# A change to a kernel

A Trainium2 kernel in raw Bass. Each change is traced through the code before it is run; then its result is given, and at the end why.

## The inputs

The reference program's inputs, by name, type and shape:

~~~text
L0_attn_a_x: float32 [4, 1024, 128]
L0_attn_a_Wk: float32 [128, 128]
L0_attn_a_Wq: float32 [128, 128]
L0_attn_a_Wv: float32 [128, 128]
L0_attn_a_Wo: float32 [128, 128]
L0_attn_a_bo: float32 [128]
L0_attn_a_kln_w: float32 [8]
L0_attn_a_kln_b: float32 [8]
L0_attn_a_qln_w: float32 [8]
L0_attn_a_qln_b: float32 [8]
L0_attn_b_ternary_factor_u: float32 [1024, 128]
L0_attn_b_ternary_factor_v: float32 [1024, 128]
L0_ffn_ln1_g: float32 [128]
L0_ffn_ln1_b: float32 [128]
L0_ffn_attn_w: float32 [128, 128]
L0_ffn_ln2_g: float32 [128]
L0_ffn_ln2_b: float32 [128]
L0_ffn_gate_w: float32 [8, 128]
L0_ffn_gate_proj: float32 [8, 512, 128]
L0_ffn_up_proj: float32 [8, 512, 128]
L0_ffn_down_proj: float32 [8, 128, 512]
~~~

## The kernel

This version passes the check below. Parts that the changes do not touch are left out, as marked.

~~~python
from contextlib import ExitStack
import concourse.bass as bass
from concourse import mybir
F32 = mybir.dt.float32
F32R = mybir.dt.float32r
BF16 = mybir.dt.bfloat16
U32 = mybir.dt.uint32
I32 = mybir.dt.int32
ALU = mybir.AluOpType
ACT = mybir.ActivationFunctionType
AX = mybir.AxisListType
P = 128
BATCH, SEQ, DIM = 4, 1024, 128
TILES = SEQ // P
ALL = BATCH * TILES
HALF = 512
EPS = 1e-5
HEADS, HD = 16, 8
GROUP = 4
GROUPS = HEADS // GROUP
# ... lines 21 to 29 left out
UNROLL = 8
HALVES = 2
HALF_NB = -(-(TOP * ALL // HALVES + EXPERTS - 1) // UNROLL) * UNROLL
NB = HALVES * HALF_NB
# ... lines 34 to 40 left out
    def __init__(self, eng, sem, base=0):
        self.eng, self.sem, self.base, self.n = eng, sem, base, 0
# ... lines 43 to 46 left out
def row_moments(dve, link, stats, mean, spread, work, tiles, spread_twice=None):
# ... lines 48 to 89 left out
def setup_phase(nc, d, k):
    with ExitStack() as ctx, ExitStack() as phase:
        def sb(name, shape, dt=F32):
            return ctx.enter_context(nc.sbuf_tensor(name, shape, dt))
        sems = []
        def sem(name):
            sems.append(ctx.enter_context(nc.semaphore(name)))
            return sems[-1]
# ... lines 98 to 137 left out
        def _(pool):
# ... lines 139 to 152 left out
            pool.memset(k["k_st"][:, :, :, :], 0.0).then_inc(apart_zero, 1)
# ... lines 154 to 156 left out
        def _(dve):
# ... lines 158 to 162 left out
            dve.memset(k["q_st"][:, :, :, :], 0.0)
# ... lines 164 to 196 left out
        phase.close()
        clear_semaphores(nc, sems)
def attention_phase(nc, d, k):
    RINGS = 6
    HALVES_OF = 2
# ... lines 202 to 208 stand in the diff
        def sb(name, shape, dt=F32):
            return ctx.enter_context(nc.sbuf_tensor(name, shape, dt))
        sems = []
        def sem(name):
            sems.append(ctx.enter_context(nc.semaphore(name)))
            return sems[-1]
        stats, mean, spread, work, dev, rstd = (sb(n, [P, TILES, 6] if n == "a_stats" else [P, TILES]) for n in
# ... lines 216 to 218 left out
        qk = sb("a_qk", [P, TILES, 2, HEADS, HD])
        qk_sq = sb("a_qk_sq", [P, 2, TILES, HEADS, HD])
        prob = [sb(f"a_prob{i}", [P, GROUP, SEQ]) for i in range(2)]
# ... lines 222 to 224 left out
        v1, q_st, k_st = k["v1"], k["q_st"], k["k_st"]
        qT, kT, qmT = ([sb(f"a_{n}{i}", [P, SEQ], F32R) for i in range(2)] for n in ("qT", "kT", "qmT"))
        maxima = sb("a_maxima", [P, TILES, GROUP, 2])
        oT = sb("a_oT", [P, SEQ])
        o_den = sb("a_o_den", [P, TILES, GROUP])
# ... lines 230 to 236 left out
        banks = [ctx.enter_context(nc.psum_tensor(f"a_bank{i}", [P, HALF], F32)) for i in range(RINGS)]
        o_acc = ctx.enter_context(nc.psum_tensor("a_o_acc", [P, SEQ], F32))
        x_in, rows_clear, link_sem, var_ready, dev_ready, z_ready, stack_ready, shift_ready = (
            sem(n) for n in ("a_x_in", "a_rows_clear", "a_link", "a_var_ready", "a_dev_ready", "a_z_ready", "a_stack_ready", "a_shift_ready"))
        squares_ready, rstd_ready, scaled_done, affine_done, v_ready = (
# ... lines 242 to 247 stand in the diff
        def heads_in(width):
            return min(GROUP, HALF // width) if HALF % width == 0 else 1
        def score_units():
            def one(j, q0, q1):
                step = heads_in(q1 - q0)
                return [(j, h, step, q0, q1) for h in range(0, GROUP, step)]
            for j in range(2):
                yield from one(j, j * P, HALF)
            for j in range(2):
                yield from one(j, HALF, SEQ)
            for j in range(2, TILES):
                lo = j * P
                for q0, q1 in ((lo, HALF), (HALF, SEQ)) if lo < HALF else ((lo, SEQ),):
                    yield from one(j, q0, q1)
        def max_units():
            for qt in range(TILES):
                w = (qt + 1) * P
                for part, (k0, k1) in enumerate(((0, min(w, HALF)), (HALF, w)) if w > HALF else ((0, w),)):
                    step = heads_in(k1 - k0) if qt else 2
                    for h in range(0, GROUP, step):
                        yield qt, h, step, k0, k1, k1 == w, part
        SCORES, MAXES = list(score_units()), list(max_units())
        assert len(SCORES) == SCORE_UNITS and len(MAXES) == MAX_UNITS
        LAST_OF = [max(i for i, s in enumerate(SCORES) if s[0] == j) for j in range(TILES)]
        DIAGONAL = {max(i for i, s in enumerate(SCORES) if s[0] == j and s[3] == j * P): j for j in range(TILES)}
        FIRST_HIGH = min(i for i, s in enumerate(SCORES) if s[3] == HALF)
# ... lines 274 to 291 stand in the diff
                        yield "empty_out", 0
                if follows and begin <= i <= end:
                    upto = -(-MAX_UNITS * (i - begin + 1) // (end - begin + 1))
                    for n in range(made, upto):
                        yield "max", n
                        if n == MAXES_LOW - 1:
                            yield "shift", 0
                    made = upto
                    if i == end:
                        yield "shift", 1
                if i > LAST_OF[0] and i in LAST_OF:
                    yield "weigh", LAST_OF.index(i) - 1
                for step in [s for s, at in enumerate(PLACE) if at == i]:
                    if prev and step == 9:
                        for n in range(HALVES_OF):
                            yield "turn_out", n
                    if prev and g == 0 and step in (13, 17):
                        for n in range(HALVES_OF):
                            yield ("turn_tokens", "project_out")[step == 17], n
                    if prep and g == 1:
                        if step < 3:
                            yield ("token_stats", "token_dev", "token_norm")[step], 0
                        if step in (6, 7):
                            yield "turn_z", step - 6
# ... lines 316 to 328 stand in the diff
                        yield "turn_low", 0
        def opening():
            for n in range(MAX_UNITS):
                yield "max", n
                if n == MAXES_LOW - 1:
                    yield "shift", 0
            yield "turn_low", 0
            yield "shift", 1
        class Units:
            def __init__(self, b, made):
                self.b, self.n = b, made - 1
            def next(self):
                self.n += 1
                return banks[self.n % RINGS]
            def wait_empty(self, eng, *emptied):
                latest = {n % RINGS: n for n in sorted((*emptied, self.n - RINGS)) if n >= 0}
                for n in latest.values():
                    self.wait_emptied(eng, n)
            def wait_full(self, eng):
                eng.wait_ge(unit_full, self.b * UNITS_BATCH + self.n + 1)
            def wait_emptied(self, eng, n):
# ... lines 350 to 356 stand in the diff
            return bank[:, 0:heads * width].rearrange("p (i w) -> p i w", w=width)
        def half_of(tile, n):
            return tile[:, n * HALF:(n + 1) * HALF]
        @block.sync
        def _(sp):
            for nb in range(1, BATCH):
                sp.dma_start(k["x"][:, nb * TILES * DIM:(nb + 1) * TILES * DIM].rearrange("p (n e) -> p n e", e=DIM),
                             d["x"][nb].rearrange("(n p) e -> p n e", p=P)).then_inc(x_in, 16)
            def clear_sent(name):
# ... lines 366 to 396 stand in the diff
            def turn_tiles(u, src, tiles, *made):
                out = u.next()
                u.wait_empty(pe, *made)
                for i, t in enumerate(tiles):
                    mm = pe.transpose(out[:, i * P:(i + 1) * P], src(t), k["ident"][:, :])
                mm.then_inc(unit_full, 1)
                return u.n
            def heads_of(stack, g):
                return lambda t: stack[:, t, g * GROUP:(g + 1) * GROUP, :].rearrange("p h s -> p (h s)")
            def tiles_of(n):
                return range(n * HALF_T, (n + 1) * HALF_T)
            def turn_z(u, nb, tiles):
                pe.wait_ge(z_ready, nb + 1)
                return turn_tiles(u, lambda t: z[:, t, :], tiles)
            def project(u, t, z_made=()):
# ... lines 412 to 420 stand in the diff
                u.wait_empty(pe, *stacks)
                if n == 0:
                    pe.wait_ge(k_spread, 16 * GROUP * (G + 1))
                for i in range(heads):
                    mm = pe.matmul(out[:, i, :], qT[g % 2][:, qt * P:(qt + 1) * P], k_apart[g % 2][:, h + i, k0:k1], start=True, stop=not masked)
# ... lines 426 to 428 left out
            def turn_shifted(u, G, g, n):
                pe.wait_ge(shift_ready, HALVES_OF * G + n + 1)
                return turn_tiles(u, heads_of(q_st, g), tiles_of(n))
# ... lines 432 to 438 left out
            def weigh(u, b, g, j, made):
                G = GROUPS * b + g
                u.wait_emptied(pe, made)
                pe.wait_ge(kept, TILES * G + j + 1)
                if j == 0:
                    if not (isinstance(G, int) and G == 0):
                        pe.wait_ge(o_free, G)
# ... lines 446 to 448 left out
                for q0, q1 in ((lo, max(lo, HALF)), (max(lo, HALF), SEQ)):
                    if q0 == q1:
                        continue
                    for h in range(GROUP):
                        mm = pe.matmul(o_acc[h * STACK:(h + 1) * STACK, q0:q1], v1[:, j, g * GROUP + h, :],
# ... lines 454 to 457 left out
            def turn_out(u, G, n):
                pe.wait_ge(o_free, G + 1)
                return turn_tiles(u, lambda t: oT[:, t * P:(t + 1) * P], tiles_of(n))
            def turn_tokens(u, n, normed):
                return turn_tiles(u, lambda t: o_tok[:, t, :, :].rearrange("p h s -> p (h s)"), tiles_of(n), normed)
            def project_out(u, n, turned):
                out = u.next()
                u.wait_empty(pe, turned)
                for i, t in enumerate(tiles_of(n)):
                    mm = pe.matmul(out[:, i * P:(i + 1) * P], o_tokT[:, t * P:(t + 1) * P], k["w_o"][:, :], start=True, stop=True)
                mm.then_inc(unit_full, 1)
            def group(u, b, g, prev, prep, follows, shifted, high=None):
                G, nb = GROUPS * b + g, (b + 1 if g == GROUPS - 1 else b)
                ahead, last_of_prev = (g + 1) % GROUPS, u.n
                score_made, stacks, z_made, normed, turned, shifted_high = {}, [], [], [], [], high
                for what, n in sequence(g, prev, prep, follows):
# ... lines 474 to 481 stand in the diff
                        shifted = turn_shifted(u, G + 1, ahead, 0)
                    elif what == "turn_high":
                        shifted_high = turn_shifted(u, G, g, 1)
                    elif what == "weigh":
                        if n == TILES - 1:
                            weigh(u, b - 1 if g == 0 else b, (g - 1) % GROUPS, n, last_of_prev)
                        else:
                            weigh(u, b, g, n, score_made[n])
                    elif what == "turn_out":
                        normed.append(turn_out(u, G - 1, n))
                    elif what == "turn_tokens":
                        turned.append(turn_tokens(u, n, normed[n]))
                    elif what == "project_out":
                        project_out(u, n, turned[n])
                    elif what == "turn_z":
                        z_made.append(turn_z(u, b + 1, tiles_of(n)))
                    elif what == "project":
                        project(u, n, z_made if n == 0 else ())
                return shifted
            u = Units(0, 0)
# ... lines 502 to 508 stand in the diff
                elif what == "turn_low":
                    shifted = turn_shifted(u, 0, 0, 0)
            high = turn_shifted(u, 0, 0, 1)
            shifted = group(u, 0, 0, False, False, True, shifted, high)
            since = u.n - shifted
            for b in range(BATCH - 1):
                u = Units(b, UNITS_BEFORE)
                shifted = u.n - since
                for g in (1, 2, 3):
                    shifted = group(u, b, g, True, True, True, shifted)
                shifted = group(u, b + 1, 0, True, True, True, shifted)
                assert u.n - shifted == since
                assert u.n + 1 == UNITS_BEFORE + UNITS_BATCH, (u.n + 1, UNITS_BEFORE + UNITS_BATCH)
            b, u = BATCH - 1, Units(BATCH - 1, UNITS_BEFORE)
            shifted = u.n - since
            for g in (1, 2, 3):
                shifted = group(u, b, g, True, False, g < GROUPS - 1, shifted)
            weigh(u, b, GROUPS - 1, TILES - 1, u.n)
            normed = [turn_out(u, GROUPS * BATCH - 1, n) for n in range(HALVES_OF)]
            turned = [turn_tokens(u, n, normed[n]) for n in range(HALVES_OF)]
            for n in range(HALVES_OF):
                project_out(u, n, turned[n])
        @block.scalar
        def _(act):
            def token_dev(nb):
                act.wait_ge(var_ready, 2 * nb + 1)
                act.activation(dev[:, :], spread[:, :], ACT.Sqrt).then_inc(dev_ready, 1)
            def first_head_dev():
                act.wait_ge(first_var, 1)
                act.activation(qk_dev[:, :, :, 0:GROUP], qk_var[:, :, :, 0:GROUP], ACT.Sqrt).then_inc(first_dev, 1)
            def head_dev(nb, heads=slice(0, HEADS)):
                act.wait_ge(var_ready, 2 * nb + 2)
# ... lines 541 to 545 left out
            def projected(u, t):
                src = u.next()
                u.wait_full(act)
                act.copy(qk[:, t, :, :, :].rearrange("p a h s -> p (a h s)"), src[:, 0:2 * DIM])
                act.copy(v_next[:, t, :, :].rearrange("p h s -> p (h s)"), src[:, 2 * DIM:3 * DIM]).then_inc(u.free(), 1)
                return u.n
            def values(u, made):
                for n in made:
                    u.wait_emptied(act, n)
                act.copy(v1[:, :, :, 0:HD], v_next[:, :, :, :]).then_inc(v_ready, 1)
            def empty(u, dst):
                src = u.next()
                u.wait_full(act)
                act.copy(dst, src[:, :]).then_inc(u.free(), 1)
            def weights(u, n):
                j, h, heads, q0, q1 = SCORES[n]
                src = by_head(u.next(), q1 - q0, heads)
                u.wait_full(act)
                act.activation(prob[j % 2][:, h:h + heads, q0:q1], src, ACT.Exp).then_inc(u.free(), 1)
            def empty_out(G):
# ... lines 566 to 572 stand in the diff
                    elif what == "turn_low":
                        empty(u, half_of(qmT[ahead % 2], 0))
                    elif what == "empty_out":
                        empty_out(G - 1)
                        if g == 0:
                            values(u, projects)
                    elif what == "turn_tokens":
                        empty(u, half_of(o_tokT, n))
                    elif what == "turn_z":
# ... lines 582 to 589 stand in the diff
                        head_dev(b + 1)
                return projects
            u = Units(0, 0)
            token_dev(0)
            for tiles in OPENING_TILES:
                empty_z(u, tiles)
            made = [projected(u, t) for t in range(TILES)]
            first_head_dev()
            values(u, made[-RINGS:])
            for i in range(4):
                empty(u, half_of((kT, qT)[i // HALVES_OF][0], i % HALVES_OF))
            head_dev(0, slice(GROUP, HEADS))
            u.n += MAX_UNITS
            for n in range(HALVES_OF):
                empty(u, half_of(qmT[0], n))
            group(u, 0, 0, False, False, True)
            for b in range(BATCH - 1):
                u = Units(b, UNITS_BEFORE)
                made = group(u, b, 1, True, True, True)
                for g in (2, 3):
                    group(u, b, g, True, True, True)
                group(u, b + 1, 0, True, True, True, made[-RINGS:])
            b, u = BATCH - 1, Units(BATCH - 1, UNITS_BEFORE)
            for g in (1, 2, 3):
                group(u, b, g, True, False, g < GROUPS - 1)
            empty_out(GROUPS * BATCH - 1)
            act.wait_ge(half_var, 1)
            half_deviations(act, k, 0).then_inc(half_dev, 1)
            u.n += HALVES_OF
            for n in range(HALVES_OF):
                empty(u, half_of(o_tokT, n))
        @block.gpsimd
        def _(pool):
            def square(nb, a, heads=slice(0, HEADS)):
                one = qk[:, :, a, heads, :]
                pool.tensor_tensor(qk_sq[:, a, :, heads, :], one, one, ALU.mult).then_inc(squares_ready, 1)
            def affine(nb, a, heads=slice(0, HEADS)):
                one = qk[:, :, a, heads, :]
                rows = [P, TILES, heads.stop - heads.start, HD]
                pool.wait_ge(rstd_ready, nb + 1)
                pool.tensor_tensor(one, one, qk_rstd[:, a, :, heads].unsqueeze(3).broadcast_to(rows), ALU.mult).then_inc(scaled_done, 1)
                for i in range(2):
# ... lines 632 to 650 stand in the diff
                mine = prob[j % 2][:, :, j * P:(j + 1) * P]
                pool.affine_select(out=mine, in_=mine, compare_op=ALU.is_ge, fill=0.0, base=0, pattern=[[0, GROUP], [1, P]],
                                   channel_multiplier=-1).then_inc(kept, 1)
            def group(u, b, g, prev, prep, follows, projects=()):
                G = GROUPS * b + g
                for what, n in sequence(g, prev, prep, follows):
                    if what == "score":
# ... lines 658 to 664 stand in the diff
                        projects = (*projects, u.n)
                    elif what == "square":
                        if n:
                            for made in projects[-RINGS:]:
                                u.wait_emptied(pool, made)
# ... lines 670 to 677 stand in the diff
                u.wait_emptied(pool, made)
            for a in (1, 0):
                square(0, a, slice(GROUP, HEADS))
# ... lines 681 to 687 stand in the diff
                u = Units(b, UNITS_BEFORE)
                made = group(u, b, 1, True, True, True)
                group(u, b, 2, True, True, True, made)
                group(u, b, 3, True, True, True)
                group(u, b + 1, 0, True, True, True)
            b, u = BATCH - 1, Units(BATCH - 1, UNITS_BEFORE)
            for g in (1, 2, 3):
                group(u, b, g, True, False, g < GROUPS - 1)
        @block.vector
        def _(dve):
            flat_stats = k["stats"][:, :, :].rearrange("p t s -> p (t s)")
            def x_tile(nb, t):
                return k["x"][:, ds((nb * TILES + t) * DIM, DIM)]
            def token_stats(link, nb):
                if not (isinstance(nb, int) and nb == 0):
                    dve.wait_ge(x_in, 16 * (BATCH - 1))
                for t in range(TILES):
                    ins = dve.bn_stats(stats[:, t, :], x_tile(nb, t))
                link(ins)
                row_moments(dve, link, stats, mean[:, :], spread[:, :], work[:, :], TILES).then_inc(var_ready, 1)
            def token_norm(link, nb):
                dve.wait_ge(dev_ready, 2 * nb + 1)
                link(dve.reciprocal(rstd[:, :], dev[:, :]))
                for t in range(TILES):
                    ins = dve.tensor_scalar(z[:, t, :], x_tile(nb, t), mean[:, t:t + 1], rstd[:, t:t + 1], ALU.subtract, ALU.mult)
                ins.then_inc(z_ready, 1)
            def square_sums(link, nb, heads=slice(0, HEADS)):
                dve.wait_ge(squares_ready, 2 * nb + 2)
# ... lines 716 to 720 left out
            def head_rstd(nb, heads=slice(0, HEADS)):
                dve.wait_ge(dev_ready, 2 * nb + 2)
                dve.reciprocal(qk_rstd[:, :, :, heads], qk_dev[:, :, :, heads]).then_inc(rstd_ready, 1)
            def first_group(u, link):
                heads = slice(0, GROUP)
                rows = [P, TILES, GROUP, HD]
                for made in range(3 + TILES - RINGS, 3 + TILES):
                    u.wait_emptied(dve, made)
                for a in range(2):
                    one = qk[:, :, a, heads, :]
# ... lines 731 to 739 left out
                for a in range(2):
                    one = qk[:, :, a, heads, :]
                    ins = dve.tensor_tensor(one, one, qk_rstd[:, a, :, heads].unsqueeze(3).broadcast_to(rows), ALU.mult)
                link(ins)
                for i in range(2):
                    for a in range(2):
                        one = qk[:, :, a, heads, :]
# ... lines 747 to 749 left out
            def stack_first(link):
                heads = slice(0, GROUP)
                key, query = qk[:, :, 1, heads, :], qk[:, :, 0, heads, :]
                ks, qs = k_st[:, :, heads, :], q_st[:, :, heads, :]
                dve.tensor_copy(ks[:, :, :, 0:HD].bitcast(F32R), key)
# ... lines 755 to 763 stand in the diff
                u.wait_full(dve)
                dve.tensor_reduce(maxima[:, qt, h:h + heads, part], src, AX.X, ALU.max).then_inc(u.free(), 1)
                return u.n
            def shift(u, link, g, n, made):
                u.wait_emptied(dve, made)
                mine, heads = slice(n * HALF_T, (n + 1) * HALF_T), slice(g * GROUP, (g + 1) * GROUP)
                if n:
                    link(dve.tensor_tensor(maxima[:, mine, :, 0], maxima[:, mine, :, 0], maxima[:, mine, :, 1], ALU.max))
                hi, lo = q_st[:, mine, heads, 3 * HD], q_st[:, mine, heads, 3 * HD + 1]
                link(dve.tensor_scalar(hi.bitcast(F32R), maxima[:, mine, :, 0], -1.0, None, ALU.mult))
                dve.scalar_tensor_tensor(out=lo.bitcast(F32R), in0=maxima[:, mine, :, 0], scalar=-1.0, in1=hi,
                                         op0=ALU.mult, op1=ALU.subtract).then_inc(shift_ready, 1)
            def normalise(u, link, g, n):
                src = u.next()
                u.wait_full(dve)
                mine = slice(n * HALF_T, (n + 1) * HALF_T)
                o = src[:, :].rearrange("p (t h s) -> p t h s", t=HALF_T, s=STACK)
                link(dve.reciprocal(o_den[:, mine, :], o[:, :, :, HD]))
                dve.tensor_tensor(o_tok[:, mine, g * GROUP:(g + 1) * GROUP, :], o[:, :, :, 0:HD],
                                  o_den[:, mine, :].unsqueeze(3).broadcast_to([P, HALF_T, GROUP, HD]), ALU.mult).then_inc(u.free(), 1)
# ... lines 784 to 790 left out
            def add_x(u, link, b, made):
                for n in made:
# ... lines 793 to 797 left out
                    ins = dve.bn_stats(flat_stats[:, ds((b * TILES + t) * 6, 6)], x_tile(b, t))
                if b == BATCH // HALVES - 1 and n == TILES // 2 - 1:
                    ins.then_inc(half_stats, 1)
            def keep_turned(u, dst):
                src = u.next()
# ... lines 803 to 814 stand in the diff
                        shift(u, link, ahead, n, made)
                    elif what == "turn_out":
                        normalise(u, link, (g - 1) % GROUPS, n)
                    elif what == "project_out":
                        projected.append(add_out(u, link, b - 1, n))
                    elif what == "add_x":
# ... lines 821 to 827 stand in the diff
                    elif what == "token_norm":
                        token_norm(link, b + 1)
                    elif what == "square_sums":
                        square_sums(link, b + 1)
                    elif what == "head_rstd":
                        head_rstd(b + 1)
# ... lines 834 to 839 left out
            square_sums(link, 0, slice(GROUP, HEADS))
            head_rstd(0, slice(GROUP, HEADS))
            u.n += 4
            for what, n in opening():
                if what == "max":
                    made = maxima_unit(u, n)
                elif what == "shift":
                    shift(u, link, 0, n, made)
# ... lines 848 to 850 left out
            group(u, link, 0, 0, False, False, True)
            before = link.n
            for b in range(BATCH - 1):
                link, u = Link(dve, link_sem, before + b * LINKS_BATCH), Units(b, UNITS_BEFORE)
                for g in (1, 2, 3):
                    group(u, link, b, g, True, True, True)
                group(u, link, b + 1, 0, True, True, True)
                assert link.n == LINKS_BATCH, link.n
            b = BATCH - 1
            link, u = Link(dve, link_sem, before + b * LINKS_BATCH), Units(b, UNITS_BEFORE)
            for g in (1, 2, 3):
                group(u, link, b, g, True, False, g < GROUPS - 1)
            dve.wait_ge(half_stats, 1)
            half_moments(dve, link, k, 0).then_inc(half_var, 1)
            for n in range(HALVES_OF):
# ... lines 866 to 872 left out
def moe_phase(nc, d, k, name, first_time, out_dram=None):
# ... lines 874 to 885 left out
    with ExitStack() as ctx, ExitStack() as phase:
        def sb(n, shape, dt=F32):
            return ctx.enter_context(nc.sbuf_tensor(f"{name}_{n}", shape, dt))
        sems = []
        def sem(n):
            sems.append(ctx.enter_context(nc.semaphore(f"{name}_{n}")))
            return sems[-1]
        def pair(n):
            return [ctx.enter_context(nc.psum_tensor(f"{name}_{n}{i}", [P, HALF], F32)) for i in range(2)]
# ... lines 895 to 1072 left out
        def _(pe):
# ... lines 1074 to 1188 left out
            end = (NB // UNROLL, 0)
# ... lines 1190 to 1281 left out
        def _(pool):
# ... lines 1283 to 1286 left out
            def centre(g):
# ... lines 1288 to 1290 left out
                pool.tensor_tensor(by_tile(h, g), by_tile(k["x"], g), over_row(k["x_mean"][:, mine]), ALU.subtract).then_inc(y_part, 1)
# ... lines 1292 to 1325 left out
        def _(dve):
# ... lines 1327 to 1338 left out
            def weight_low(c):
                e, mat, cols = chunk(c)
                dve.wait_ge(weight_hi, c - DOWNS + 1)
                dve.tensor_tensor(w_lo[mat][:, cols], out[c % 2][:, :], w_hi[mat][:, cols].bitcast(F32), ALU.subtract).then_inc(weight_free, 1)
# ... lines 1343 to 1440 left out
            dve.tensor_tensor(second[:, :], second[:, :], best[:, :], ALU.subtract).then_inc(gap_ready, 1)
# ... lines 1442 to 1446 left out
            def rows_in(b, fresh):
# ... lines 1448 to 1456 left out
                dve.tensor_tensor(t_lo[p][:, :], t32[p][:, :], t_hi[p][:, :].bitcast(F32), ALU.subtract).then_inc(t_lo_ready, 1)
# ... lines 1458 to 1509 left out
def message_phase(nc, k):
# ... lines 1511 to 1517 left out
    with ExitStack() as ctx, ExitStack() as phase:
        def sb(n, shape, dt=F32):
            return ctx.enter_context(nc.sbuf_tensor(f"m_{n}", shape, dt))
        sems = []
        def sem(n):
            sems.append(ctx.enter_context(nc.semaphore(f"m_{n}")))
            return sems[-1]
        def ps(n, width):
            return ctx.enter_context(nc.psum_tensor(f"m_{n}", [P, width], F32))
        mean, spread, work, dev, rstd = (sb(n, [P, ALL]) for n in ("mean", "spread", "work", "dev", "rstd"))
# ... lines 1528 to 1621 left out
        def _(pe):
            def turn_z(b):
# ... lines 1624 to 1745 left out
        def _(act):
            def deviation(i):
                mine = slice(i * LATE, (i + 1) * LATE)
                act.wait_ge(var_ready, i + 1)
                act.activation(dev[:, mine], spread[:, mine], ACT.Sqrt).then_inc(dev_ready, 1)
# ... lines 1751 to 1811 left out
        def _(pool):
            def low_factors(m, p):
                pool.wait_ge(uv_taken, 2 * m + 2)
                pool.tensor_tensor(own_lo[p][:, :], uv32[:, :], own_hi[p][:, :].bitcast(F32), ALU.subtract).then_inc(lo_ready, 1)
            def message_weights(n, c):
# ... lines 1817 to 1823 left out
                pool.tensor_tensor(fin_lo[:, :, :], fin_w[:, :, :], fin_hi[:, :, :].bitcast(F32), ALU.subtract).then_inc(fin_w_ready, 1)
# ... lines 1825 to 1834 left out
        def _(dve):
            flat_stats = k["stats"][:, :, :].rearrange("p t s -> p (t s)")
            link = Link(dve, link_sem)
            def moments(i):
                mine = slice(i * LATE, (i + 1) * LATE)
                row_moments(dve, link, k["stats"][:, mine, :], mean[:, mine], spread[:, mine], work[:, mine], LATE).then_inc(var_ready, 1)
# ... lines 1841 to 1873 left out
            def low_z(b):
                for i in range(2):
                    dve.wait_ge(zT_high, 2 * b + i + 1)
                    dve.tensor_tensor(permuted(zT_lo[:, :], i), natural(unit[i][:, :]), permuted(zT_hi[:, :].bitcast(F32), i),
                                      ALU.subtract).then_inc(zT_ready, 1)
            def weights(m, c, p):
# ... lines 1880 to 1884 left out
                dve.tensor_tensor(w_lo[p][:, :], src, w_hi[p][:, :].bitcast(F32), ALU.subtract).then_inc(w_ready, 1)
# ... lines 1886 to 1891 left out
            def empty_targets(n):
                dve.wait_ge(v2_high, n + 1)
                dve.tensor_tensor(v2T_lo[:, :], v2_ps[:, :], v2T_hi[:, :].bitcast(F32), ALU.subtract).then_inc(v2_taken, 1)
            def empty_sources(n, g):
                dve.wait_ge(v1_high, 2 * n + g + 1)
                cols = slice(g * 2 * P, (g + 1) * 2 * P)
                dve.tensor_tensor(v1T_lo[:, cols], v1_ps[:, cols], v1T_hi[:, cols].bitcast(F32), ALU.subtract).then_inc(v1_taken, 1)
# ... lines 1899 to 2026 left out
~~~

## The check

Each version is built for the chip and then run in the instruction-level simulator with its race detector on. The run must end, and the outputs must be finite and agree with the reference within bounds. A version can fail by a data race, a semaphore race, a deadlock, NaN or inf, wrong values, a read of memory that it has not written, or a refusal by the build. The simulator fills memory that was never written with NaN and refuses most reads of bytes that still belong to an earlier tile.

## Change 1, to the kernel above

~~~diff
--- before.py
+++ after.py
@@ -202,7 +202,7 @@
     HALF_T = TILES // HALVES_OF
     SCORE_UNITS, MAX_UNITS = 38, 39
     UNITS_AHEAD = 3 + TILES + 4 + MAX_UNITS + 2
-    UNITS_BEFORE = UNITS_AHEAD + SCORE_UNITS + MAX_UNITS + 4 + 1
+    UNITS_BEFORE = UNITS_AHEAD + SCORE_UNITS + MAX_UNITS + 4 + 1 + 2
     UNITS_BATCH = GROUPS * (SCORE_UNITS + MAX_UNITS + 4 + 2 + 2) + 2 + TILES + 2 + 2
     LINKS_BATCH = 30
     with ExitStack() as ctx, ExitStack() as phase:
@@ -242,6 +242,7 @@
             sem(n) for n in ("a_squares_ready", "a_rstd_ready", "a_scaled_done", "a_affine_done", "a_v_ready"))
         first_var, first_dev, rounded = sem("a_first_var"), sem("a_first_dev"), sem("a_rounded")
         half_stats, half_var, half_dev = (sem(n) for n in ("a_half_stats", "a_half_var", "a_half_dev"))
+        queries_rounded, queries_ready = sem("a_queries_rounded"), sem("a_queries_ready")
         unit_full, kept, weighed, o_free, k_spread = (sem(n) for n in ("a_unit_full", "a_kept", "a_weighed", "a_o_free", "a_k_spread"))
         unit_free = [sem(f"a_unit_free{i}") for i in range(RINGS)]
         block = phase.enter_context(nc.Block())
@@ -274,18 +275,27 @@
         MAXES_LOW = sum(1 for m in MAXES if m[0] < HALF_T)
         PLACE = (1, 3, 5, 7, 9, 11, 13, 15, 16, 17, 19, 21, 22, 23, 24, 26, 28, 30, 32, 34, 35, 36, 36, 37)
         def sequence(g, prev, prep, follows):
-            first_stack = 4 if g == GROUPS - 1 else 0
-            begin, end, made = PLACE[first_stack + 4], 36, 0
+            keys_ahead = prep or g < HALVES_OF
+            begin, end, made = PLACE[4], 36, 0
+            if prev and follows:
+                yield "spread", 0
             for i in range(SCORE_UNITS):
                 yield "score", i
                 if g == 1 and i == 0:
-                    yield "stack_heads", 3
+                    yield "stack_keys", 3
+                    yield "stack_queries", 3
                 for step in [s for s, at in enumerate(PLACE) if at == i]:
+                    if follows and not prev and step == 0:
+                        for n in range(HALVES_OF):
+                            yield "keys", n
+                        yield "spread", 0
                     if prev and step == 1:
                         yield "turn_high", 0
-                    if follows and first_stack <= step < first_stack + 2:
-                        for n in range(2):
-                            yield "stack", 2 * (step - first_stack) + n
+                    if follows and step == (0 if prev else 1):
+                        for n in range(HALVES_OF):
+                            yield "queries", n
+                    if keys_ahead and step in (16, 17):
+                        yield "keys", step - 16
                     if prev and step == 2:
                         yield "weigh", TILES - 1
                     if prev and step == 4:
@@ -316,13 +326,12 @@
                         if step in (11, 13, 15, 17):
                             for n in range(2):
                                 yield "project", step - 11 + n
-                    if prep and g == 2 and step in (1, 3, 5, 6, 7, 9, 12):
+                    if prep and g == 2 and step in (1, 3, 5, 6, 7, 9, 11, 12, 17):
                         yield {1: ("square", 1), 3: ("square", 0), 5: ("square_sums", 0), 6: ("head_dev", 0), 7: ("head_rstd", 0),
-                               9: ("affine", 1), 12: ("affine", 0)}[step]
-                    if prep and g == 3 and step in (0, 9):
-                        yield "stack_heads", step // 9
-                    if prep and g == 0 and prev and step == 9:
-                        yield "stack_heads", 2
+                               9: ("affine", 1), 11: ("stack_keys", 0), 12: ("affine", 0), 17: ("stack_queries", 0)}[step]
+                    if prep and g in (3, 0) and prev and step == 9:
+                        for what in ("stack_keys", "stack_queries"):
+                            yield what, (g + 2) % GROUPS
                     if prev and g == 0 and step >= 18 and step <= 22:
                         yield ("add_x", 0) if step == 18 else ("out_stats", step - 19)
                     if follows and step == 18:
@@ -350,7 +359,7 @@
                 eng.wait_ge(unit_free[n % RINGS], self.b * (UNITS_BATCH // RINGS) + n // RINGS + 1)
             def free(self):
                 return unit_free[self.n % RINGS]
-        assert UNITS_BATCH % RINGS == 0 and UNITS_BEFORE % RINGS == 0
+        assert UNITS_BATCH % RINGS == 0
         def head_rows(h):
             return slice(h * STACK, (h + 1) * STACK)
         def by_head(bank, width, heads):
@@ -366,31 +375,37 @@
                 for rows in k["sent_rows", name]:
                     for n in range(0, HALF_NB, RING):
                         sp.dma_start(rows[n * P:(n + RING) * P, :].rearrange("(n p) e -> p n e", p=P), k["clear_rows"][:, :, :]).then_inc(rows_clear, 16)
-            def spread(u, g):
-                u.wait_emptied(sp, u.n)
+            def spread(u, g, made):
+                u.wait_emptied(sp, made)
                 for h in range(GROUP):
                     rows = head_rows(h)
                     sp.dma_start(k_apart[g % 2][rows, h, :].bitcast(F32), kT[g % 2][rows, :].bitcast(F32)).then_inc(k_spread, 16)
-            def group(u, g, prev, prep, follows):
+            def group(u, g, prev, prep, follows, keys=None):
                 for what, n in sequence(g, prev, prep, follows):
-                    if what in ("score", "stack", "max", "turn_low", "turn_high", "turn_out", "turn_tokens", "project_out", "turn_z", "project"):
+                    if what == "spread":
+                        if prev:
+                            u.wait_full(sp)
+                        spread(u, (g + 1) % GROUPS, keys)
+                    if what in ("score", "keys", "queries", "max", "turn_low", "turn_high", "turn_out", "turn_tokens", "project_out", "turn_z", "project"):
                         u.next()
-                    if what == "stack" and n == 1:
-                        spread(u, (g + 1) % GROUPS)
+                    if what == "keys":
+                        keys = u.n
+                return keys
             u = Units(0, 0)
             u.n += 3 + TILES + 2
-            spread(u, 0)
+            spread(u, 0, u.n)
             clear_sent("f1")
             u.n += 2 + MAX_UNITS + 2
-            group(u, 0, False, False, True)
+            keys = group(u, 0, False, False, True)
             clear_sent("f2")
             for b in range(BATCH - 1):
                 u = Units(b, UNITS_BEFORE)
                 for g in (1, 2, 3, 0):
-                    group(u, g, True, True, True)
+                    keys = group(u, g, True, True, True, keys)
+                keys -= UNITS_BATCH
             u = Units(BATCH - 1, UNITS_BEFORE)
             for g in (1, 2, 3):
-                group(u, g, True, False, g < GROUPS - 1)
+                keys = group(u, g, True, False, g < GROUPS - 1, keys)
             sp.wait_ge(rows_clear, 16 * 2 * HALVES * (HALF_NB // RING))
         @block.tensor
         def _(pe):
@@ -412,9 +427,12 @@
                 out = u.next()
                 u.wait_empty(pe, *z_made)
                 pe.matmul(out[:, 0:3 * DIM], zT[:, t * P:(t + 1) * P], k["w_qkv"][:, :], start=True, stop=True).then_inc(unit_full, 1)
-            def turn_stack(u, nb, g, n):
+            def turn_keys(u, nb, g, n):
                 pe.wait_ge(stack_ready, GROUPS * nb + g + 1)
-                return turn_tiles(u, heads_of((k_st, q_st)[n // HALVES_OF], g), tiles_of(n % HALVES_OF))
+                return turn_tiles(u, heads_of(k_st, g), tiles_of(n))
+            def turn_queries(u, nb, g, n):
+                pe.wait_ge(queries_ready, GROUPS * nb + g + 1)
+                return turn_tiles(u, heads_of(q_st, g), tiles_of(n))
             def maxima_unit(u, G, g, n, stacks=()):
                 qt, h, heads, k0, k1, masked, _ = MAXES[n]
                 out = by_head(u.next(), k1 - k0, heads)
@@ -474,8 +492,13 @@
                     if what == "score":
                         scores(u, g, n, {0: (shifted,), FIRST_HIGH: (shifted_high,)}.get(n, ()))
                         score_made[SCORES[n][0]] = u.n
-                    elif what == "stack":
-                        stacks.append(turn_stack(u, nb, ahead, n))
+                    elif what == "keys":
+                        if prev or stacks:
+                            turn_keys(u, b + (g + 2) // GROUPS, (g + 2) % GROUPS, n)
+                        else:
+                            turn_keys(u, nb, ahead, n)
+                    elif what == "queries":
+                        stacks.append(turn_queries(u, nb, ahead, n))
                     elif what == "max":
                         maxima_unit(u, G + 1, ahead, n, stacks if n == 0 else ())
                     elif what == "turn_low":
@@ -502,7 +525,9 @@
             z_made = {tiles[0]: turn_z(u, 0, tiles) for tiles in OPENING_TILES}
             for t in range(TILES):
                 project(u, t, (z_made[t],) if t in z_made else ())
-            stacks = [turn_stack(u, 0, 0, i) for i in range(4)]
+            for i in range(HALVES_OF):
+                turn_keys(u, 0, 0, i)
+            stacks = [turn_queries(u, 0, 0, i) for i in range(HALVES_OF)]
             for what, n in opening():
                 if what == "max":
                     maxima_unit(u, 0, 0, n, stacks if n == 0 else ())
@@ -566,7 +591,7 @@
                 act.wait_ge(weighed, G + 1)
                 act.copy(oT[:, :], o_acc[:, :]).then_inc(o_free, 1)
             def group(u, b, g, prev, prep, follows, projects=()):
-                G, ahead = GROUPS * b + g, (g + 1) % GROUPS
+                G, ahead, queried = GROUPS * b + g, (g + 1) % GROUPS, False
                 for what, n in sequence(g, prev, prep, follows):
                     if what == "score":
                         weights(u, n)
@@ -582,8 +607,11 @@
                         empty_z(u, range(n * HALF_T, (n + 1) * HALF_T))
                     elif what == "project":
                         projects = (*projects, projected(u, n))
-                    elif what in ("stack", "max", "turn_high", "turn_out", "project_out"):
+                    elif what == "keys" and (prev or queried):
+                        empty(u, half_of(kT[g % 2], n))
+                    elif what in ("keys", "queries", "max", "turn_high", "turn_out", "project_out"):
                         u.next()
+                        queried = queried or what == "queries"
                     elif what == "token_dev":
                         token_dev(b + 1)
                     elif what == "head_dev":
@@ -632,19 +660,23 @@
                     w = k["ln_rows"][:, (2 * a + i) * HD:(2 * a + i + 1) * HD].unsqueeze(1).unsqueeze(1).broadcast_to(rows)
                     pool.wait_ge(scaled_done, 4 * nb + 2 * (1 - a) + i + 1)
                     pool.tensor_tensor(one, one, w, (ALU.mult, ALU.add)[i]).then_inc((scaled_done, affine_done)[i], 1)
-            def stack_heads(nb, g):
+            def stack_keys(nb, g):
                 heads = slice(g * GROUP, (g + 1) * GROUP)
-                key, query = qk[:, :, 1, heads, :], qk[:, :, 0, heads, :]
-                ks, qs = k_st[:, :, heads, :], q_st[:, :, heads, :]
+                key, ks = qk[:, :, 1, heads, :], k_st[:, :, heads, :]
+                pool.wait_ge(affine_done, 2 * nb + 1)
+                pool.tensor_copy(ks[:, :, :, 0:HD].bitcast(F32R), key).then_inc(rounded, 1)
+                pool.wait_ge(rounded, GROUPS * nb + g)
+                pool.tensor_tensor(ks[:, :, :, 2 * HD:3 * HD].bitcast(F32R), key, ks[:, :, :, 0:HD], ALU.subtract)
+                pool.tensor_copy(ks[:, :, :, HD:2 * HD], ks[:, :, :, 0:HD]).then_inc(stack_ready, 1)
+            def stack_queries(nb, g):
+                heads = slice(g * GROUP, (g + 1) * GROUP)
+                query, qs = qk[:, :, 0, heads, :], q_st[:, :, heads, :]
                 pool.wait_ge(affine_done, 2 * nb + 2)
                 pool.memset(qs[:, :, :, 3 * HD:3 * HD + 2], 0.0)
-                pool.tensor_copy(ks[:, :, :, 0:HD].bitcast(F32R), key)
-                pool.tensor_copy(qs[:, :, :, 0:HD].bitcast(F32R), query).then_inc(rounded, 1)
-                pool.wait_ge(rounded, GROUPS * nb + g)
-                pool.tensor_tensor(ks[:, :, :, 2 * HD:3 * HD].bitcast(F32R), key, ks[:, :, :, 0:HD], ALU.subtract)
+                pool.tensor_copy(qs[:, :, :, 0:HD].bitcast(F32R), query).then_inc(queries_rounded, 1)
+                pool.wait_ge(queries_rounded, GROUPS * nb + g)
                 pool.tensor_tensor(qs[:, :, :, HD:2 * HD].bitcast(F32R), query, qs[:, :, :, 0:HD], ALU.subtract)
-                pool.tensor_copy(ks[:, :, :, HD:2 * HD], ks[:, :, :, 0:HD])
-                pool.tensor_copy(qs[:, :, :, 2 * HD:3 * HD], qs[:, :, :, 0:HD]).then_inc(stack_ready, 1)
+                pool.tensor_copy(qs[:, :, :, 2 * HD:3 * HD], qs[:, :, :, 0:HD]).then_inc(queries_ready, 1)
             def keep(u, G, j, made):
                 u.wait_emptied(pool, made)
                 pool.tensor_tensor(steps[:, j:j + 1], ones_column, ones_column, ALU.add)
@@ -658,7 +690,7 @@
                         u.next()
                         if n in DIAGONAL:
                             keep(u, G, DIAGONAL[n], u.n)
-                    elif what in ("stack", "max", "turn_low", "turn_high", "turn_out", "turn_tokens", "project_out", "turn_z"):
+                    elif what in ("keys", "queries", "max", "turn_low", "turn_high", "turn_out", "turn_tokens", "project_out", "turn_z"):
                         u.next()
                     elif what == "project":
                         u.next()
@@ -670,8 +702,10 @@
                         square(b + 1, n)
                     elif what == "affine":
                         affine(b + 1, n)
-                    elif what == "stack_heads":
-                        stack_heads(b + 1 if g == GROUPS - 1 else b, n)
+                    elif what == "stack_keys":
+                        stack_keys(b + 1 if g in (2, 3) else b, n)
+                    elif what == "stack_queries":
+                        stack_queries(b + 1 if g in (2, 3) else b, n)
                 return projects
             u = Units(0, 0)
             for made in range(3 + TILES - RINGS, 3 + TILES):
@@ -681,7 +715,8 @@
             for a in (1, 0):
                 affine(0, a, slice(GROUP, HEADS))
             for g in (1, 2):
-                stack_heads(0, g)
+                stack_keys(0, g)
+                stack_queries(0, g)
             u.n += UNITS_AHEAD
             group(u, 0, 0, False, False, True)
             for b in range(BATCH - 1):
@@ -755,9 +790,9 @@
                 link(dve.tensor_copy(qs[:, :, :, 0:HD].bitcast(F32R), query))
                 dve.tensor_tensor(ks[:, :, :, 2 * HD:3 * HD].bitcast(F32R), key, ks[:, :, :, 0:HD], ALU.subtract)
                 dve.tensor_tensor(qs[:, :, :, HD:2 * HD].bitcast(F32R), query, qs[:, :, :, 0:HD], ALU.subtract)
-                dve.tensor_copy(ks[:, :, :, HD:2 * HD], ks[:, :, :, 0:HD])
-                dve.tensor_copy(qs[:, :, :, 2 * HD:3 * HD], qs[:, :, :, 0:HD])
-                dve.memset(qs[:, :, :, 3 * HD:3 * HD + 2], 0.0).then_inc(stack_ready, 1)
+                dve.tensor_copy(ks[:, :, :, HD:2 * HD], ks[:, :, :, 0:HD]).then_inc(stack_ready, 1)
+                dve.tensor_copy(qs[:, :, :, 2 * HD:3 * HD], qs[:, :, :, 0:HD]).then_inc(queries_ready, 1)
+                dve.memset(qs[:, :, :, 3 * HD:3 * HD + 2], 0.0)
             def maxima_unit(u, n):
                 qt, h, heads, k0, k1, _, part = MAXES[n]
                 src = by_head(u.next(), k1 - k0, heads)
@@ -803,12 +838,15 @@
                 u.wait_full(dve)
                 dve.tensor_copy(dst, src[:, :]).then_inc(u.free(), 1)
             def group(u, link, b, g, prev, prep, follows):
-                ahead, projected = (g + 1) % GROUPS, []
+                ahead, projected, queried = (g + 1) % GROUPS, [], False
                 for what, n in sequence(g, prev, prep, follows):
                     if what == "max":
                         made = maxima_unit(u, n)
-                    elif what == "stack":
-                        keep_turned(u, half_of((kT, qT)[n // HALVES_OF][ahead % 2], n % HALVES_OF))
+                    elif what == "queries":
+                        keep_turned(u, half_of(qT[ahead % 2], n))
+                        queried = True
+                    elif what == "keys" and not (prev or queried):
+                        keep_turned(u, half_of(kT[ahead % 2], n))
                     elif what == "turn_high":
                         keep_turned(u, half_of(qmT[g % 2], 1))
                     elif what == "shift":
@@ -821,7 +859,7 @@
                         add_x(u, link, b - 1, projected)
                     elif what == "out_stats":
                         out_stats(b - 1, n)
-                    elif what in ("score", "turn_low", "turn_tokens", "turn_z", "project"):
+                    elif what in ("score", "keys", "turn_low", "turn_tokens", "turn_z", "project"):
                         u.next()
                     elif what == "token_stats":
                         token_stats(link, b + 1)
~~~

### Trace

1. Hunks in order.
- UNITS_BEFORE gains 2.
- New semaphores queries_rounded and queries_ready.
- `sequence`: "stack" becomes "keys", "queries" and "spread", and stack_heads splits in two.
- The RINGS assert on UNITS_BEFORE goes.
- SP: spread takes `made`, and `group` carries `keys`.
- PE: turn_stack splits into turn_keys (stack_ready) and turn_queries (queries_ready), and the call sites follow.
- ACT empties later keys into kT[g%2].
- Pool: stack_heads splits into stack_keys and stack_queries, over k_st, q_st, rounded and queries_rounded.
- DVE stack_first: increments move. DVE group: keeps queries, and keys only in the first group.

2. Unit counts. With g=0, prev False, the generator yields keys 2 (step 0), queries 2 (step 1), and keys 2 at steps 16 and 17, since `prep or g < HALVES_OF` holds. That is 6 against 4 before, so the added 2 in UNITS_BEFORE matches. In a steady batch each of g=1,2,3,0 yields 2 keys and 2 queries, which is the 4 inside UNITS_BATCH. In the last batch g=1 still yields keys (1 < 2), for group 3; g=2 and g=3 do not, and no later group exists. UNITS_BEFORE is now 56+38+39+4+1+2 = 140, not a multiple of 6. Does anything need that? Banks are n % RINGS and the free count is b*(UNITS_BATCH//RINGS)+n//RINGS+1 over a running n. UNITS_BATCH is 4*85+14 = 354 = 6*59, so moving the base by one batch keeps the bank and adds 59 to each count. The numbering closes.

3. Who empties keys. In the first group the early pair comes before any query: DVE has `not (prev or queried)` true and writes kT[ahead%2]; ACT takes u.next(). The late pair has queried true on both: ACT empties into kT[g%2] and DVE steps past. With prev, ACT empties all. PE uses `prev or stacks`: stacks is empty for the early pair, so it turns group 1, then group 2. The three engines agree.

4. May ACT write kT[g%2] at step 16 of group g? Its spread reader was issued no later than group g-1, and the max units made for g had PE wait `k_spread, 16 * GROUP * (G + 1)`. ACT's wait_full on a later unit follows that wait, so the DMA has landed. The bodies of scores are left out, so whether scores read kT is not seen.

5. Spread. With prev, SP does u.wait_full on the last unit of the previous group, then waits for `keys` to be emptied. The k_apart buffer it overwrites, [(g+1)%2], was last used by group g-1, whose PE work ends with that unit. `keys -= UNITS_BATCH` rebases after each batch; for the first batch keys is an absolute index in Units(0, ...), which also has b=0. The increment of an earlier spread is fully waited for by PE before the next is issued, so k_spread counts stay unmixed.

6. Pool stacks. `rounded` for (0,1) waits 1 and Pool's first increment gives 1; for (1,0) it waits 4 after three earlier plus its own. queries_rounded counts the same way. stack_keys waits affine_done >= 2*nb+1, and affine for a=1 runs first, so keys are final. In g=2 stack_keys(…,0) comes at step 11 and the keys turn at 16; stack_queries at 17 precedes the queries turned in g=3 at step 0. For g=3 and g=0 step 9 stacks groups 1 and 2, turned at 16. stack_queries places its memset of columns 24:26 first, ahead of the copy that increments queries_ready. No deadlock appears in these orders.

7. stack_ready has two incrementers, DVE for (0,0) and Pool afterwards. Pool's affine waits rstd_ready, which the printed DVE lines raise in `head_rstd(0, slice(GROUP, HEADS))`. The call of stack_first stands among left-out lines, presumably before it; this is not shown. The same holds for queries_ready.

8. stack_first on DVE, new order:
`dve.tensor_copy(ks[:, :, :, HD:2 * HD], ...).then_inc(stack_ready, 1)`
`dve.tensor_copy(qs[:, :, :, 2 * HD:3 * HD], ...).then_inc(queries_ready, 1)`
`dve.memset(qs[:, :, :, 3 * HD:3 * HD + 2], 0.0)`
The memset, formerly the instruction that carried the increment, now follows it and increments nothing. What bytes does the consumer read? turn_queries(u,0,0,n) transposes `stack[:, t, g * GROUP:(g + 1) * GROUP, :]`, 4 heads with the whole last axis. A 128-wide transpose means STACK = 32, so columns 24 and 25 of heads 0 to 3 are included.

9. Is there another edge from that memset to PE? PE waits queries_ready >= 0+0+1 = 1, which the copy before the memset meets. Opening units: z 0 to 2 and projects 0 to 7 occupy units 0 to 10, keys 11 and 12, queries 13 and 14. Unit 13's wait_empty names unit 7 and unit 14's names unit 8; both are project units freed by ACT's `act.copy(v_next...)`. So neither wait touches DVE progress after the copy. Could key banks provide an order? Units 11 and 12 are emptied by ACT too, and PE waits for neither here. Nothing makes PE wait for the memset.

10. Does the equal value excuse it? setup_phase has `dve.memset(k["q_st"][:, :, :, :], 0.0)`, so PE reads 0.0 either way and the numbers stay right. The two accesses are nonetheless a DVE write and a PE read of the same SBUF bytes, unordered. The architecture page of the Trainium skill says engines run in parallel and meet only through semaphores; being next in the DVE queue gives the memset no completion before the increment of its predecessor.

11. Later DVE writes to those columns, in shift, come after maxima that depend on PE's query turns, so they stay ordered. The memset itself precedes shift in the same queue, and shift first waits, in `u.wait_emptied(dve, made)`, for the increment of DVE's own later `tensor_reduce`.

12. Ranking. The deciding fault is the opening-group memset racing PE's transpose of q_st; it exists on every schedule, since no happens-before path is present, and it is met before the first score. Counts, ring numbering and spread order hold from the printed lines, so no hang is forecast. With the detector on, a data race on q_st columns 24:26 is the expected first failure.

Verdict before the run: it fails with a data race (chance of passing: 7 in 100).

### Result

The version failed with a data race.

~~~text
RaceCondition: Single-core race (core 0)
READ(q_st) without proper synchronization with prior op WRITE(q_st) which is DVE instruction #60, but this READ is only synchronized with DVE instructions through #59.
Prior Instruction I-7911 : DVE Memset out=[dt.float32@q_st_set+24:[[4096, 128], [512, 8], [32, 4], [1, 2]]] mode=Const constant=0 
Current Instruction I-350 :  PE Matmult wait:S[a_unit_free1]>=2 out=[dt.float32@a_bank1_set:[[512, 128], [1, 128]]] in=[dt.float32@ident_set:[[128, 128], [1, 128]], dt.float32@q_st_set:[[4096, 128], [1, 128]]] start_tensor_calc=True stop_tensor_calc=True is_transpose=True tile_size=(128, 128) tile_position=(0, 0) 
~~~

## Trying a fix

Steps 8 and 9 found it. DVE #60 is the memset of `q_st` from element 24; #59 is the copy raising `queries_ready`. PE's I-350 waits `a_unit_free1` >= 2, unit 7's emptying, which supplies no edge. The increment must move to the memset, DVE's last write.

~~~diff
--- before.py
+++ after.py
@@ -792,6 +792,6 @@
                 dve.tensor_tensor(qs[:, :, :, HD:2 * HD].bitcast(F32R), query, qs[:, :, :, 0:HD], ALU.subtract)
                 dve.tensor_copy(ks[:, :, :, HD:2 * HD], ks[:, :, :, 0:HD]).then_inc(stack_ready, 1)
-                dve.tensor_copy(qs[:, :, :, 2 * HD:3 * HD], qs[:, :, :, 0:HD]).then_inc(queries_ready, 1)
-                dve.memset(qs[:, :, :, 3 * HD:3 * HD + 2], 0.0)
+                dve.tensor_copy(qs[:, :, :, 2 * HD:3 * HD], qs[:, :, :, 0:HD])
+                dve.memset(qs[:, :, :, 3 * HD:3 * HD + 2], 0.0).then_inc(queries_ready, 1)
             def maxima_unit(u, n):
                 qt, h, heads, k0, k1, _, part = MAXES[n]
~~~

PE's wait for `queries_ready` >= 1 now covers every DVE write of the first query stack, the memset included. The total stays one increment, and `stack_ready` still follows all key writes. Pool's `stack_queries` already clears its columns before its increment. No unit number or link count moves. The remaining risk is a later fault hidden by this early stop, most likely the early overwrite of `kT` if the left-out score lines read it. Chance of passing: 86 in 100.

The patched version passed the check.

The pass confirms that `then_inc(queries_ready, 1)` on the memset supplies the missing order; the patched version was not run on a chip. It cures the fault and keeps the split; only PE's first query turns now also wait for that memset. "every DVE write of the first query stack" is too wide: `shift` writes columns 24 and 25 later, under `shift_ready`. The forecast's `kT` risk, a guess at left-out lines, did not show.

## Why change 1 failed

The deciding rule is in the message: a read must be ordered after the write, and a semaphore covers only the work up to its increment. The Trainium skill's architecture page says that engines meet only through semaphores. Before the change, the memset itself carried `then_inc(stack_ready, 1)`, and `turn_stack` waited for it.

On a chip this pair is likely harmless (not run): `setup_phase` already zeroes `q_st`, and no printed line writes these columns before this memset, so either order reads 0.0.

The trace in hindsight. The forecast was right, for the real cause. Steps 8 and 9 decided it.

Three steps are worded loosely. Step 8 says "new order", while the instructions of `stack_first` keep their order and only the increments move. Step 5 says that the PE work of group g-1 ends with the last unit of that group, but its last `weigh` and its `turn_out` run in group g; `turn_out` reads `oT`, and the one input of `weigh` that is printed is `v1`, so the conclusion about `k_apart` does not fall. Step 6 says that what step 9 of `sequence` stacks is "turned at 16"; that is so for the keys, while the queries are turned in the next group at step 0.

Recounted: 56 + 38 + 39 + 4 + 1 + 2 = 140; 4 * 85 + 14 = 354 = 6 * 59; `rounded` reaches 4 at (1, 0).

Step 7 rested on left-out lines for the call of `stack_first`, and step 4 left the body of `scores` open. The patched version passes with only the increment moved, so for the simulator both doubts close, along with the counts and spread order of steps 2 to 6. Step 10's equal values agree with the printed code, but no run shows them on a chip.

To carry over. When an increment moves to an earlier instruction of the producer, as when one semaphore is split into two, check that it still sits on or after the last write, on that engine, that the waiter's read must follow, constant columns included, unless another wait orders that write before the read.
